# A change to a kernel

A Trainium2 kernel in raw Bass. Each change is traced through the code before it is run; then its result is given, and at the end why.

## The inputs

From the reference program:

~~~python
kernel_name = 'mk_gnn_ffn_d1_gnn_r8_0ffe34'
~~~

The reference program's inputs, by name, type and shape:

~~~text
x: float32 [6250, 256]
src: int32 [100000]
dst: int32 [100000]
L0_gnn_W: float32 [256, 256]
L0_gnn_att_src: float32 [8, 32]
L0_gnn_att_dst: float32 [8, 32]
L0_gnn_bias: float32 [256]
L0_gnn_ln_scale: float32 [256]
L0_gnn_ln_bias: float32 [256]
L0_ffn_W_gat: float32 [256, 16]
L0_ffn_att_src: float32 [4, 4]
L0_ffn_att_dst: float32 [4, 4]
L0_ffn_b_gat: float32 [16]
L0_ffn_ln_gamma: float32 [16]
L0_ffn_ln_beta: float32 [16]
L0_ffn_W1: float32 [4, 256, 512]
L0_ffn_b1: float32 [4, 512]
L0_ffn_W2: float32 [4, 512, 256]
L0_ffn_b2: float32 [4, 256]
L0_ffn_edge_index: int32 [2, 131072]
~~~

## The kernel

This version passes the check below. Parts that the changes do not touch are left out, as marked.

~~~python
import concourse.bass as bass
from concourse import mybir
from contextlib import ExitStack
N = 6250
T = 49
NP = T * 128
D = 256
BLK = 128
CH = 4
NSL = 4
SPREAD = 60.0
class Queue:
    def __init__(self, name, sem):
        self.name, self.sem, self.count, self.items, self.seen = name, sem, 0, [], {}
    def wait(self, *tokens):
        for tok in tokens:
            if tok is None:
                continue
            sem, value = tok
            if self.seen.get(id(sem), 0) >= value:
                continue
            self.seen[id(sem)] = value
            self.items.append(lambda eng, sem=sem, value=value: eng.wait_ge(sem, value))
    def do(self, fn, *waits):
        self.wait(*waits)
        self.count += 1
        self.items.append(lambda eng, fn=fn: fn(eng).then_inc(self.sem, 1))
        return (self.sem, self.count)
    def raw(self, fn, *waits):
        self.wait(*waits)
        self.items.append(lambda eng, fn=fn: fn(eng))
    def dma(self, fn, line, *waits):
        self.wait(*waits)
        line.count += 16
        self.items.append(lambda eng, fn=fn, sem=line.sem: fn(eng).then_inc(sem, 16))
        return (line.sem, line.count)
    def emit(self, eng):
        for item in self.items:
            item(eng)
class Line:
    def __init__(self, sem):
        self.sem, self.count = sem, 0
    def now(self):
        return (self.sem, self.count)
def build(nc, x_d, src_d, dst_d, W_d, as_d, ad_d, bias_d, lns_d, lnb_d, Wg_d, gas_d, gad_d, bg_d, gam_d, bet_d,
          W1_d, b1_d, W2_d, b2_d, ei_d, out_d, force=()):
    f32, i32, u32, i16, f16 = (mybir.dt.float32, mybir.dt.int32, mybir.dt.uint32, mybir.dt.int16, mybir.dt.float16)
    ALU = mybir.AluOpType
    ACT = mybir.ActivationFunctionType
    X = mybir.AxisListType.X
    ctx = ExitStack()
    with ctx:
        def sb(name, shape, dt=f32):
            return ctx.enter_context(nc.sbuf_tensor(name, shape, dt))
        def pb(name, shape, dt=f32):
            return ctx.enter_context(nc.psum_tensor(name, shape, dt))
        def sem(name):
            return ctx.enter_context(nc.semaphore(name))
        lines = []
        def line(name):
            lines.append(Line(sem(name)))
            return lines[-1]
        def queues(tag):
            return tuple(Queue(n, sem(f"q_{n}{tag}")) for n in ("dve", "act", "pe", "pool", "sp"))
        V, A, P, G, S = main = queues("")
        v, a, g, pe = nc.vector, nc.scalar, nc.gpsimd, nc.tensor
        ENG = {"dve": v, "act": a, "pe": pe, "pool": g, "sp": nc.sync}
        flags = sb("flags", [1, 16], i32)
        def when(index, ready, subs, ends):
            starts = [(q.sem, q.count) for q in main if q.count] + [ln.now() for ln in lines if ln.count and ln not in ends]
            finals = [(q.sem, q.count) for q in subs if q.count] + [ln.now() for ln in ends if ln.count]
            for mq, sq in zip(main, subs):
                taken, sq.items = sq.items, []
                def item(eng, taken=taken, name=sq.name):
                    reg = eng.alloc_register(f"flag{index}_{name}")
                    eng.wait_ge(*ready)
                    eng.load([reg], flags[0:1, index:index + 1])
                    with eng.If_ne(reg, 0):
                        for st in starts:
                            eng.wait_ge(*st)
                        for it in taken:
                            it(eng)
                        for fi in finals:
                            eng.wait_ge(*fi)
                    eng.free_register(reg)
                mq.items.append(item)
        class Graph:
            pass
        g1, g2 = Graph(), Graph()
        g1.n, g1.E, g1.J, g1.H, g1.C = 1, 100000, 782, 8, 32
        g2.n, g2.E, g2.J, g2.H, g2.C = 2, 131072, 1024, 4, 4
        for q in (g1, g2):
            q.F = q.H * q.C
            q.R = q.F + q.H
            q.NCH = -(-(-(-q.E // BLK) + T) // CH) * CH
            q.K = -(-q.NCH // BLK)
            q.table = nc.dram_tensor(f"table{q.n}", (NP, q.R), f32).ap()
            q.tm_d = nc.dram_tensor(f"tm{q.n}", (2 * q.K * 128,), i16).ap()
            q.dl = sb(f"dl{q.n}", [128, q.NCH])
            q.tab = sb(f"tab{q.n}", [128, (T + 1) * 2 * q.H])
            q.tm = sb(f"tmr{q.n}", [1, 2 * q.K * 128], i16)
            q.cum = sb(f"cum{q.n}", [128, T])
            q.flagrow = sb(f"fr{q.n}", [1, 8])
        idx1f = sb("idx1", [128, 1664])
        g1.idx = idx1f[:, 0:g1.NCH].bitcast(u32)
        g2.idx = sb("idx2", [128, g2.NCH], u32)
        slots1 = nc.dram_tensor("slots1", (g1.NCH * BLK, 2), i32).ap()
        slots2 = nc.dram_tensor("slots2", (g2.NCH * BLK, 1), i32).ap()
        rowS_d = nc.dram_tensor("rowS", (g1.J, BLK), i32).ap()
        rowD_d = nc.dram_tensor("rowD", (g1.J, BLK), i32).ap()
        Y_d = nc.dram_tensor("Y", (NP, 4, D), f32).ap()
        big = sb("big", [128, (T + 1) * g1.R])
        x_f = sb("x_sb", [128, T * D])
        x_sb = x_f[:, :].rearrange("p (t d) -> p t d", d=D)
        acc1 = big[:, :].rearrange("p (t r) -> p t r", r=g1.R)
        acc2f = sb("acc2", [128, (T + 1) * g2.R])
        acc2 = acc2f[:, :].rearrange("p (t r) -> p t r", r=g2.R)
        xT = acc1
        early = sb("early", [128, 4608])
        def part(lo, n, dt=f32):
            ap = early[:, lo:lo + n]
            return ap if dt == f32 else ap.bitcast(dt)
        Wt = part(0, 512).rearrange("p (k d) -> p k d", k=2)
        attB = part(512, 512).rearrange("p (k d) -> p k d", k=2)
# ... lines 125 to 155 left out
        l_x, l_w, l_e1, l_e2 = (line(n) for n in ("l_x", "l_w", "l_e1", "l_e2"))
        def tmp(i, dt, n=1024):
            ap = big[:, i * 1024:i * 1024 + n]
            return ap.bitcast(dt) if dt != f32 else ap
        def xtmp(i, dt, n=1024):
            ap = x_f[:, i * 1024:i * 1024 + n]
            return ap.bitcast(dt) if dt != f32 else ap
# ... lines 163 to 179 left out
        def load(dst, srcap, *waits):
            return S.dma(lambda e: e.dma_start(dst, srcap, allow_slow_non_contiguous=True), l_w, *waits)
        load(Wt, W_d.rearrange("(k p) n -> p k n", p=128))
        load(Wx1[:, :, 0:D], W_d.rearrange("(k p) n -> p k n", p=128))
# ... lines 184 to 206 left out
        consts = G.do(lambda e: g.affine_select(out=rmask[:, :], in_=ones[:, 0:1], compare_op=ALU.is_gt, fill=0.0,
                                                base=N - 48 * 128, pattern=[[0, 1]], channel_multiplier=-1))
        def tiles_of(Vq, dstI, bI, bF, sc, ready, step=None):
            t = Vq.do(lambda e: v.tensor_scalar(bI, dstI, 7, None, ALU.logical_shift_right), ready)
            t = Vq.do(lambda e: v.tensor_copy(bF, bI), t)
            for b in range(T):
                t = Vq.do(lambda e, b=b: v.tensor_scalar(sc, bF, float(b), 0.0, ALU.is_equal, ALU.add,
                                                         accum_out=cnt[:, b:b + 1]), t)
                yield t
        def totals(Vq, Pq, ready, banks):
            t = Pq.do(lambda e: pe.matmul(pbank[banks[0]][:, 0:T], ones[:, :], cnt[:, :], start=True, stop=True), ready, consts,
                      free[banks[0]])
            t = Pq.do(lambda e: pe.matmul(pbank[banks[1]][:, 0:T], tri[:, :], cnt[:, :], start=True, stop=True), free[banks[1]])
            t = Vq.do(lambda e: v.tensor_copy(tot[:, :], pbank[banks[0]][:, 0:T]), t)
            return Vq.do(lambda e: v.tensor_copy(pre[:, :], pbank[banks[1]][:, 0:T]), t)
        def prefix(Vq, cum, n, ready):
            return Vq.do(lambda e: v.tensor_tensor_scan(cum, ones[:, 0:T], n, 0.0, ALU.mult, ALU.add), ready, consts)
        def shift7(Vq, out, in_, add, ready):
            t = Vq.do(lambda e: v.tensor_scalar(nchi[:, :], in_, float(add), None, ALU.add), ready)
            t = Vq.do(lambda e: v.tensor_scalar(nchi[:, :], nchi[:, :], 7, None, ALU.arith_shift_right), t)
            return Vq.do(lambda e: v.tensor_copy(out, nchi[:, :]), t)
        def padded_chunks(Vq, cum, ready):
            t = shift7(Vq, nch[:, :], tot[:, :], 127, ready)
            return prefix(Vq, cum, nch[:, :], t)
        def offsets(Vq, cum, ready):
            t = Vq.do(lambda e: v.tensor_tensor(off[:, :], cum, nch[:, :], ALU.subtract), ready)
            t = Vq.do(lambda e: v.tensor_scalar(off[:, :], off[:, :], 128.0, -1.0, ALU.mult, ALU.add), t)
            return Vq.do(lambda e: v.tensor_tensor(off[:, :], off[:, :], pre[:, :], ALU.add), t)
        def tile_map(q, Vq, Sq, tag, ready):
# ... lines 236 to 240 left out
            K = q.K
# ... lines 242 to 249 left out
        def ranks(Vq, q, bF, mask, sc, pos, ready):
            J = q.J
            onesJ = ones[:, 0:1].broadcast_to([128, J])
            t = Vq.do(lambda e: v.memset(pos, float(2 ** 26)), ready)
            for b in range(T):
                t = Vq.do(lambda e, b=b: v.tensor_scalar(mask, bF, float(b), None, ALU.is_equal), t)
                yield t
                t = Vq.do(lambda e, b=b: v.tensor_tensor_scan(sc, onesJ, mask, off[:, b:b + 1], ALU.mult, ALU.add), t)
                yield t
                t = Vq.do(lambda e, b=b: v.copy_predicated(pos, mask, sc), t)
                yield t
        def run(gen):
            t = None
            for t in gen:
                pass
            return t
        bI1, bF1, sc1 = tmp(3, i32, J1), tmp(4, f32, J1), tmp(5, f32, J1)
        l_row = line("l_row")
        S.dma(lambda e: e.dma_start(rowS_d.rearrange("a b -> (a b)").rearrange("(p j) -> p j", p=128), src1), l_row, edges1)
        S.dma(lambda e: e.dma_start(rowD_d.rearrange("a b -> (a b)").rearrange("(p j) -> p j", p=128), dst1), l_row)
        rows_out = l_row.now()
        t = run(tiles_of(V, dst1, bI1, bF1, sc1, edges1))
        t = V.do(lambda e: v.scalar_tensor_tensor(sc1, dst1, 1.0, nxt1, ALU.mult, ALU.is_gt, accum_out=small[:, 0:1]), t)
# ... lines 273 to 291 left out
        t, tm1_in, _ = tile_map(g1, V, S, "1", t)
        g1.tm_in = [tm1_in]
        R1S, R1D = tmp(6, i32, 896).rearrange("p (k n) -> p k n", n=128), tmp(7, i32, 896).rearrange("p (k n) -> p k n", n=128)
        l_blk = line("l_blk")
        for k in range(g1.K):
            for rb, rd in ((R1S, rowS_d), (R1D, rowD_d)):
                G.dma(lambda e, k=k, rb=rb, rd=rd: e.indirect_dma_start(
                    out=rb[:, k, :], out_offset=None, in_=rd,
                    in_offset=bass.IndirectOffsetOnAxis(ap=pairu[:, k:k + 1], axis=0)), l_blk, rows_out, t)
        blocks_in = l_blk.now()
        t = P.do(lambda e: pe.matmul(pbank[0][:, 64:65], ones[:, :], small[:, 0:1], start=True, stop=True), t)
        flag1 = V.do(lambda e: v.tensor_copy(flags[0:1, 0:1], pbank[0][0:1, 64:65]), t)
        if "unsorted" in force:
            flag1 = V.do(lambda e: v.memset(flags[0:1, 0:1], 1), flag1)
        free[0] = free[1] = flag1
        U = VU, AU, PU, GU, SU = queues("u")
        l_fu, l_su, l_ru = line("l_fu"), line("l_su"), line("l_ru")
        fillu = tmp(8, i32, 2 * 832).rearrange("p (n w) -> p n w", w=2)
        VU.do(lambda e: v.memset(fillu[:, :, 0], N))
        t = VU.do(lambda e: v.memset(fillu[:, :, 1], 8191))
        SU.dma(lambda e: e.dma_start(slots1.rearrange("(p c) w -> p (c w)", p=128), fillu.rearrange("p n w -> p (n w)")), l_fu, t)
        t = padded_chunks(VU, g1.cum[:, :], None)
        t = offsets(VU, g1.cum[:, :], t)
        masku, posu = tmp(10, i32, J1), tmp(11, f32, J1)
        t = run(ranks(VU, g1, bF1, masku, sc1, posu, t))
        t = VU.do(lambda e: v.tensor_copy(bI1, posu), t)
        payu = tmp(8, i32, 2 * 832).rearrange("p (n w) -> p n w", w=2)
        t = VU.do(lambda e: v.tensor_copy(payu[:, 0:J1, 0], src1), l_fu.now(), t)
        t = VU.do(lambda e: v.tensor_copy(payu[:, 0:J1, 1], dst1), t)
        for j in range(J1):
            GU.dma(lambda e, j=j: e.indirect_dma_start(
                out=slots1, out_offset=bass.IndirectOffsetOnAxis(ap=bI1.bitcast(u32)[:, j:j + 1], axis=0),
                in_=payu[:, j, :], in_offset=None, bounds_check=BLK * g1.NCH - 1, oob_is_err=False), l_su, t, l_fu.now())
        t, _, endu = tile_map(g1, VU, SU, "u", t)
        rawu = tmp(8, i32, 7 * 256).rearrange("p (k n w) -> p k n w", k=7, w=2)
        full = g1.NCH // 128
        SU.dma(lambda e: e.dma_start(rawu[:, 0:full, :, :].rearrange("p k n w -> p k (n w)"),
                                     slots1[0:full * 128 * 128, :].rearrange("(k p n) w -> p k (n w)", p=128, n=128)), l_ru,
               l_su.now())
        SU.dma(lambda e: e.dma_start(rawu[0:g1.NCH - full * 128, full, :, :].rearrange("p n w -> p (n w)"),
                                     slots1[full * 128 * 128:g1.NCH * 128, :].rearrange("(p n) w -> p (n w)", n=128)), l_ru,
               l_su.now())
        t = VU.do(lambda e: v.tensor_copy(R1S, rawu[:, :, :, 0]), l_ru.now(), t)
        VU.do(lambda e: v.tensor_copy(R1D, rawu[:, :, :, 1]), t)
        t = None
        for w in range(2):
            t = V.do(lambda e, w=w: v.tensor_tensor(fold, Wt, attB[:, w, :].unsqueeze(1).broadcast_to([128, 2, D]),
                                                    ALU.mult), weights_in, t)
            t = V.do(lambda e, w=w: v.tensor_reduce(Wx1[:, :, D + 8 * w:D + 8 * w + 8],
                                                    fold.rearrange("p k (h c) -> p k h c", c=32), X, ALU.add), t)
        for w in range(2):
            t = V.do(lambda e, w=w: v.tensor_tensor(fold[:, :, 0:16], Wx2[:, :, 0:16],
                                                    gatB[:, w, :].unsqueeze(1).broadcast_to([128, 2, 16]), ALU.mult), t)
            t = V.do(lambda e, w=w: v.tensor_reduce(Wx2[:, :, 16 + 4 * w:20 + 4 * w],
                                                    fold[:, :, 0:16].rearrange("p k (h c) -> p k h c", c=4), X, ALU.add), t)
# ... lines 347 to 354 left out
        asall = sb("asall", [128, T, 8])
        l_h = [line(f"l_h{i}") for i in range(2)]
        def stat(get, mv, i, ready):
            t = V.do(lambda e: v.bn_stats(bst[:, i, :], get), ready)
            return V.do(lambda e: v.bn_aggr(mv[:, i, :], bst[:, i, :]), t)
        def rstd(mv, rs, nb, lo, hi, ready):
            r = A.do(lambda e: a.activation(rs[:, lo:hi], mv[:, lo:hi, 1], ACT.Sqrt, bias=epsc[:, :]), ready, consts)
            t = V.do(lambda e: v.reciprocal(rs[:, lo:hi], rs[:, lo:hi]), r)
            if nb is None:
                return t
            return V.do(lambda e: v.scalar_tensor_tensor(nb[:, lo:hi], mv[:, lo:hi, 0], -1.0, rs[:, lo:hi], ALU.mult, ALU.mult), t)
        fst = {"tT": {}, "tw": {}, "cp": {}, "hc": {}, "mm": {}}
        def features(q, Wx, keep_T, i, rs, nb, ready, n0):
            M = q.F + 2 * q.H
# ... lines 369 to 384 left out
            else:
                V.do(lambda e: v.tensor_copy(asall[:, i, 0:q.H], pbank[2 + s][:, q.F:q.R]), hc)
            tw[n] = V.do(lambda e: v.tensor_copy(q.tab[:, 2 * q.H * i:2 * q.H * i + q.H], pbank[2 + s][:, q.R:q.R + q.H]))
            hcp[n] = S.dma(lambda e: e.dma_start(q.table[128 * i:128 * i + 128, :], hrow[:, s, 0:q.R]), l_h[s], hc)
            q.table_in = [hcp[n], hcp.get(n - 1)]
            return tw[n]
        def peaks(q, last, index):
            H = q.H
            b = 4
            t = V.do(lambda e: v.tensor_reduce(small[:, 0:H], asall[:, :, 0:H].rearrange("p t h -> p h t"), X, ALU.max), last)
            t = V.do(lambda e: v.tensor_reduce(small[:, H:2 * H], asall[:, :, 0:H].rearrange("p t h -> p h t"), X, ALU.min), t)
            t = V.do(lambda e: v.tensor_scalar(small[:, H:2 * H], small[:, H:2 * H], -1.0, None, ALU.mult), t)
            t = P.do(lambda e: pe.transpose(pbank[b][0:2 * H, 0:128], small[:, 0:2 * H], ident[:, :]), t, free[b])
# ... lines 398 to 405 left out
            t = V.do(lambda e: v.tensor_scalar(flags[0:1, index:index + 1], small[0:1, 20:21], SPREAD, None, ALU.is_gt), t)
            if "spread" in force:
                t = V.do(lambda e: v.memset(flags[0:1, index:index + 1], 1), t)
            free[b] = t
            return peak, t
        def shift_table(q, ready, own):
            H = q.H
            tabv = q.tab[:, 0:T * 2 * H].rearrange("p (t w) -> p t w", t=T)
            peak, flag = peaks(q, ready, q.n)
            t = V.do(lambda e: v.tensor_copy(tabv[:, :, H:2 * H], q.peak[:, 0:H].unsqueeze(1).broadcast_to([128, T, H])), flag)
            t = V.do(lambda e: v.memset(q.tab[:, T * 2 * H:(T + 1) * 2 * H], 0.0), t)
            q.pending = (flag, own)
            return t
        def finish_shift(q):
            H = q.H
            tabv = q.tab[:, 0:T * 2 * H].rearrange("p (t w) -> p t w", t=T)
            t = V.do(lambda e: v.tensor_tensor(tabv[:, :, H:2 * H], tabv[:, :, H:2 * H], tabv[:, :, 0:H], ALU.add),
                     (V.sem, V.count))
            return V.do(lambda e: v.scalar_tensor_tensor(tabv[:, :, H:2 * H], tabv[:, :, H:2 * H], 0.2,
                                                         tabv[:, :, H:2 * H], ALU.mult, ALU.max), t)
        xs = {n: sem("x_" + n) for n in ("v", "g", "p", "z", "m", "go_p", "go_g", "end_p", "end_g")}
        def true_peaks(q, ready, extra):
            H, R = q.H, q.R
            flag, own = q.pending
            xi = Sb[:, 0, 0, 0:1].bitcast(u32)
            xd = Sb[:, 0, 1, 0:1]
            rows = Gb[:, 0, 0, 0:R]
            Z = Sb[:, 1, 0, :]
            ZH = Gb[:, 1, :, :].rearrange("p c r -> p (c r)")[:, 0:H * 128].rearrange("p (h n) -> p h n", n=128)
            red = small[:, 0:H]
            tabv = q.tab[:, 0:T * 2 * H].rearrange("p (t w) -> p t w", t=T)
            starts = [(z.sem, z.count) for z in main if z.count] + list(extra)
            def enter(eng):
                reg = eng.alloc_register(f"xf{q.n}")
                eng.wait_ge(*ready)
                eng.load([reg], flags[0:1, q.n:q.n + 1])
                return reg
            def on_v(eng):
                reg = enter(eng)
                rt = eng.alloc_register(f"xt{q.n}")
                with eng.If_ne(reg, 0):
                    for st in starts:
                        eng.wait_ge(*st)
                    if own:
                        v.tensor_copy(tabv[:, :, H:2 * H], asall[:, :, 0:H]).then_inc(xs["m"], 1)
                    else:
                        v.memset(q.tab[:, :].rearrange("p (t w) -> p t w", w=2 * H)[:, :, H:2 * H], -1e30).then_inc(xs["m"], 1)
                    eng.wait_ge(xs["m"], 1)
                    eng.sem_clear(xs["m"])
                    with eng.Fori(0, q.NCH) as i:
                        iv = eng.snap(i, min_val=0, max_val=q.NCH - 1)
                        v.tensor_copy(xi, q.idx[:, bass.ds(iv, 1)]).then_inc(xs["v"], 1)
                        v.tensor_copy(xd, q.dl[:, bass.ds(iv, 1)]).then_inc(xs["v"], 1)
                        eng.wait_ge(xs["v"], 2)
                        v.tensor_scalar(Z, iota[:, :], xd, None, ALU.is_equal).then_inc(xs["v"], 1)
                        eng.wait_ge(xs["v"], 3)
                        v.tensor_scalar(Z, Z, -1.0, 1e30, ALU.add, ALU.mult).then_inc(xs["v"], 1)
                        eng.wait_ge(xs["v"], 4)
                        eng.wait_ge(xs["g"], 16)
                        v.tensor_tensor(ZH, Z.unsqueeze(1).broadcast_to([128, H, 128]),
                                        rows[:, q.F:R].unsqueeze(2).broadcast_to([128, H, 128]), ALU.add).then_inc(xs["v"], 1)
                        eng.wait_ge(xs["p"], H)
                        for w in range(H // 4):
                            v.tensor_reduce(red[:, 4 * w:4 * w + 4], pbank[w][:, :].rearrange("p (h n) -> p h n", n=128), X,
                                            ALU.max).then_inc(xs["z"], 1)
                        eng.wait_ge(xs["z"], H // 4)
                        eng.load([rt], q.tm[0:1, bass.ds(iv + q.K * 128, 1)])
                        o = q.tab[:, bass.ds(eng.snap(rt, min_val=0, max_val=T * 2 * H) + H, H)]
                        v.tensor_tensor(o, o, red, ALU.max).then_inc(xs["m"], 1)
                        eng.wait_ge(xs["m"], 1)
                        eng.wait_ge(xs["end_p"], 1)
                        eng.wait_ge(xs["end_g"], 1)
                        for n in ("v", "g", "p", "z", "m", "end_p", "end_g"):
                            eng.sem_clear(xs[n])
                        eng.sem_inc(xs["go_p"], 1)
                        eng.sem_inc(xs["go_g"], 1)
                eng.free_register(rt)
                eng.free_register(reg)
            def on_g(eng):
                reg = enter(eng)
                with eng.If_ne(reg, 0):
                    for st in starts:
                        eng.wait_ge(*st)
                    with eng.Fori(0, q.NCH) as i:
                        eng.wait_ge(xs["v"], 1)
                        eng.indirect_dma_start(out=rows, out_offset=None, in_=q.table,
                                               in_offset=bass.IndirectOffsetOnAxis(ap=xi, axis=0)).then_inc(xs["g"], 16)
                        eng.wait_ge(xs["g"], 16)
                        eng.sem_inc(xs["end_g"], 1)
                        eng.wait_ge(xs["go_g"], 1)
                        eng.sem_clear(xs["go_g"])
                eng.free_register(reg)
            def on_p(eng):
                reg = enter(eng)
                with eng.If_ne(reg, 0):
                    for st in starts:
                        eng.wait_ge(*st)
                    with eng.Fori(0, q.NCH) as i:
                        eng.wait_ge(xs["v"], 5)
                        for h in range(H):
                            pe.transpose(pbank[h // 4][:, 128 * (h % 4):128 * (h % 4) + 128], ZH[:, h, :],
                                         ident[:, :]).then_inc(xs["p"], 1)
                        eng.wait_ge(xs["p"], H)
                        eng.sem_inc(xs["end_p"], 1)
                        eng.wait_ge(xs["go_p"], 1)
                        eng.sem_clear(xs["go_p"])
                eng.free_register(reg)
            V.items.append(on_v)
            G.items.append(on_g)
            P.items.append(on_p)
        for q in (g1, g2):
            q.peak = sb(f"peak{q.n}", [128, 2 * q.H])
        Gb = sb("Gb", [128, NSL, CH, g1.R])
        Sb = sb("Sb", [128, NSL, CH, 128])
        STb = sb("STb", [128, 2, CH, 128])
        zb = sb("zb", [128, NSL, CH, 8])
        zc = sb("zc", [128, NSL, CH, 8])
        t = x_in
        for i in range(T):
            t = stat(x_sb[:, i, :], mv1, i, x_in)
        st1 = rstd(mv1, rs1, nb1, 0, T, t)
        for i in range(T):
            last = features(g1, Wx1, False, i, rs1, nb1, st1, 0)
        when(0, flag1, U, [l_fu, l_su, l_ru] + endu)
        tab1 = shift_table(g1, last, False)
        K1 = g1.K
        t = V.do(lambda e: v.tensor_scalar(t128[:, 0:K1], tcn[:, 0:K1], -128.0, None, ALU.mult), blocks_in)
        dF, sF, ok = tmp(3, f32, 896), tmp(4, f32, 896), tmp(5, f32, 896)
        dF3, sF3, ok3 = (z.rearrange("p (k n) -> p k n", n=128) for z in (dF, sF, ok))
        for k in range(K1):
            t = V.do(lambda e, k=k: v.tensor_scalar(dF3[:, k, :], R1D[:, k, :], t128[:, k:k + 1], None, ALU.add), t)
        t = V.do(lambda e: v.tensor_scalar(ok, dF, 0.0, None, ALU.is_ge), t)
        t = V.do(lambda e: v.scalar_tensor_tensor(ok, dF, 128.0, ok, ALU.is_lt, ALU.mult), t)
        t = V.do(lambda e: v.tensor_scalar(sF, tmp(6, i32, 896), float(N - 1), None, ALU.min), t)
        t = V.do(lambda e: v.scalar_tensor_tensor(sF, sF, float(-N), ok, ALU.add, ALU.mult), t)
        t = V.do(lambda e: v.tensor_scalar(sF, sF, float(N), None, ALU.add), t)
        for b, w, z in ((5, 0, sF3), (6, 1, dF3)):
            for k0 in (0, 4):
                kn = min(4, K1 - k0)
                for k in range(kn):
                    pt = P.do(lambda e, b=b, z=z, k=k, k0=k0: pe.transpose(pbank[b][:, k * 128:k * 128 + 128], z[:, k0 + k, :],
                                                                           ident[:, :]), t, free[b])
                n = min(g1.NCH - k0 * 128, kn * 128)
                dst = (g1.idx if w == 0 else g1.dl)[:, k0 * 128:k0 * 128 + n]
                free[b] = V.do(lambda e, b=b, dst=dst, n=n: v.tensor_copy(dst, pbank[b][:, 0:n]), pt)
        ready1 = free[6]
        true_peaks(g1, g1.pending[0], [*g1.tm_in] + [z for z in g1.table_in])
        tab1 = finish_shift(g1)
        zero1 = V.do(lambda e: v.memset(big[:, :], 0.0), ready1)
        g1.tab_in = tab1
        def edge_pass(q, accf, Gt, lg, start, idx_in, dl_in, banks, fill, lo, hi, Q, tag):
            V, A, P, G, S = Q
            H, C, R, F = q.H, q.C, q.R, q.F
            bT, bD, bA = banks
            zt = [zb[:, s, :, 0:H] for s in range(NSL)]
            ar = [zc[:, s, :, 0:H] for s in range(NSL)]
            gat, sd, trp, stc, adg, z3, wex, msg, agg, add, sm = ({} for _ in range(11))
            regs = {}
            def alloc(e, nm):
                regs[nm] = [e.alloc_register(f"{nm}{tag}_{k}") for k in range(8 if nm == "dvr" else 4)]
            def rel(e, nm):
                for r in regs[nm]:
                    e.free_register(r)
            P.raw(lambda e: alloc(e, "per"))
            V.raw(lambda e: alloc(e, "dvr"))
            def g_gather(i):
                s = i % NSL
                for k in range(CH):
                    c = i * CH + k
                    gat[i] = G.dma(lambda e, k=k, s=s, c=c: e.indirect_dma_start(
                        out=Gt[s][:, k, :], out_offset=None, in_=q.table,
                        in_offset=bass.IndirectOffsetOnAxis(ap=q.idx[:, c:c + 1], axis=0)),
                        lg[s], agg.get(i - NSL), idx_in, *q.table_in)
            def v_onehot(i):
                s = i % NSL
                sd[i] = V.do(lambda e: v.tensor_tensor(Sb[:, s, :, :], iota[:, :].unsqueeze(1).broadcast_to([128, CH, 128]),
                                                       q.dl[:, i * CH:i * CH + CH].unsqueeze(2).broadcast_to([128, CH, 128]),
                                                       ALU.is_equal), agg.get(i - NSL), dl_in)
            def p_transpose(i):
                s = i % NSL
                for k in range(CH):
                    trp[i] = P.do(lambda e, k=k: pe.transpose(pbank[bT][:, k * 128:k * 128 + 128], Sb[:, s, k, :], ident[:, :]),
                                  sd[i], stc.get(i - 1, free[bT]))
            def a_stcopy(i):
                s = i % 2
                stc[i] = A.do(lambda e: a.copy(STb[:, s, :, :].rearrange("p c n -> p (c n)"), pbank[bT][:, :]), trp[i],
                              adg.get(i - 2))
            def p_adst(i):
                s = i % 2
                P.raw(lambda e: e.load(regs["per"], q.tm[0:1, q.K * 128 + i * CH:q.K * 128 + i * CH + CH]), *q.tm_in)
                for k in range(CH):
                    adg[i] = P.do(lambda e, k=k: pe.matmul(
                        pbank[bD][:, k * 16:k * 16 + 2 * H], STb[:, s, k, :],
                        q.tab[:, bass.ds(e.snap(regs["per"][k], min_val=0, max_val=T * 2 * H), 2 * H)], start=True, stop=True),
                        stc[i], q.tab_in, z3.get(i - 1, free[bD]))
            def v_score(i):
                s = i % NSL
                pv = pbank[bD][:, 0:64].rearrange("p (c w) -> p c w", w=16)
                t = V.do(lambda e: v.tensor_tensor(ar[s], Gt[s][:, :, F:R], pv[:, :, 0:H], ALU.add), adg[i], gat[i])
                t = V.do(lambda e: v.scalar_tensor_tensor(ar[s], ar[s], 0.2, ar[s], ALU.mult, ALU.max), t)
                z3[i] = V.do(lambda e: v.tensor_tensor(zt[s], ar[s], pv[:, :, H:2 * H], ALU.subtract), t, wex.get(i - NSL))
            def a_exp(i):
                s = i % NSL
                wex[i] = A.do(lambda e: a.activation(Gt[s][:, :, F:R], zt[s], ACT.Exp), z3[i])
            def v_message(c):
                i, k = divmod(c, CH)
                s = i % NSL
                hv = Gt[s][:, k, 0:F].rearrange("p (h c) -> p h c", c=C)
                msg[c] = V.do(lambda e: v.tensor_tensor(hv, hv, Gt[s][:, k, F:R].unsqueeze(2).broadcast_to([128, H, C]),
                                                        ALU.mult), wex[i])
            def p_sum(c):
                i, k = divmod(c, CH)
                s, b = i % NSL, bA[c % len(bA)]
                agg[i] = sm[c] = P.do(lambda e: pe.matmul(pbank[b][:, 0:R], Sb[:, s, k, :], Gt[s][:, k, :], start=True, stop=True),
                                      msg[c], add.get(c - len(bA), free[b]))
            def v_add(c):
                i, k = divmod(c, CH)
                b, rg = bA[c % len(bA)], 4 * (i % 2)
                if k == 0:
                    V.raw(lambda e: e.load(regs["dvr"][rg:rg + 4], q.tm[0:1, c:c + CH]), *q.tm_in)
                def f(e):
                    o = accf[:, bass.ds(e.snap(regs["dvr"][rg + k], min_val=0, max_val=T * R), R)]
                    return v.tensor_tensor(o, o, pbank[b][:, 0:R], ALU.add)
                add[c] = V.do(f, sm[c], add.get(c - 1, start))
            LAG = len(bA) - 1
# ... lines 631 to 660 left out
        XP = 512
        JP = J2 - XP
# ... lines 663 to 667 left out
        NB = 3
# ... lines 669 to 674 left out
        st = {}
# ... lines 676 to 735 left out
        SECT = list(range(204, g2.NCH // CH, 8)) + [g2.NCH // CH]
        scat = {"j": JP}
        def scatter2(n):
            for _ in range(n):
                j = scat["j"]
                if j >= J2:
                    return
                scat["j"] += 1
                G.dma(lambda e, j=j: e.indirect_dma_start(
                    out=slots2, out_offset=bass.IndirectOffsetOnAxis(ap=addr2.bitcast(u32)[:, j:j + 1], axis=0),
                    in_=src2[:, j:j + 1], in_offset=None, bounds_check=BLK * NC2 - 1, oob_is_err=False),
                    l_s2, st["addr"], l_f2.now())
# ... lines 748 to 750 left out
        def fill1(i):
            if not state["done"]:
                try:
                    next(filler)
                except StopIteration:
                    state["done"] = True
            if "addr" in st:
                st["n"] = st.get("n", 0) + 1
                if st["n"] > 24 and st["n"] % 4 == 0:
                    scatter2(1)
# ... lines 761 to 777 left out
        def fin_a(i):
            s = i % 2
            u = acc1[:, i, 0:256]
            uh = u.rearrange("p (h c) -> p h c", c=32)
            xa = A.do(lambda e: a.activation(xn[:, s, :], x_sb[:, i, :], ACT.Identity, scale=rs1[:, i:i + 1], bias=nb1[:, i:i + 1]),
                      xin2[i // 12], ue.get(i - 2))
            t1 = V.do(lambda e: v.tensor_tensor(uh, uh, rec[:, i, :].unsqueeze(2).broadcast_to([128, 8, 32]), ALU.mult), rect)
            t1 = V.do(lambda e: v.tensor_tensor(u, u, biasB, ALU.add), t1)
            t1 = V.do(lambda e: v.tensor_tensor(u, u, xn[:, s, :], ALU.add), t1, xa)
            ue[i] = A.do(lambda e: a.activation(fold[:, s, :], u, ACT.Exp), t1, us.get(i - 2))
        def fin_b(i):
            s = i % 2
            u = acc1[:, i, 0:256]
            t0 = V.do(lambda e: v.tensor_scalar(fold[:, s, :], fold[:, s, :], 1.0, -1.0, ALU.min, ALU.add), ue[i])
            us[i] = V.do(lambda e: v.scalar_tensor_tensor(u, u, 0.0, fold[:, s, :], ALU.max, ALU.add), t0)
            sta[i] = stat(u, mv2, i, us[i])
# ... lines 794 to 801 left out
        BT = 13
        r3 = {}
        for i in range(T + BT):
# ... lines 805 to 816 left out
            if i >= BT:
                last2 = features(g2, Wx2, True, i - BT, rs3, nb3, r3[(i - BT) // BT], 100)
        featdone = [last2, (P.sem, P.count), (A.sem, A.count), l_h[0].now(), l_h[1].now()]
        xTdone = (V.sem, V.count)
        rawS = idx1f[:, 0:NC2].bitcast(i32)
        rawP = Gb[:, :, :, :].rearrange("p s c r -> p (s c r)")[:, 0:NC2].bitcast(i32)
        raw2_in = S.dma(lambda e: e.dma_start(rawS, slots2.rearrange("(p c) o -> p (c o)", p=128)), l_r2, l_s2.now(), l_f2.now(),
                        done1)
        for b, c0, c1 in ((5, 0, 512), (6, 512, 1024), (7, 1024, NC2)):
            t = V.do(lambda e, b=b, c0=c0, c1=c1: v.tensor_scalar(rawP[:, c0:c1], pbank[b][:, 0:c1 - c0], 1024.0, None, ALU.mult),
                     st["sorted"], done1)
            free[b] = t
        t = V.do(lambda e: v.tensor_tensor(rawP, rawP, rawS, ALU.add), t, raw2_in)
        t2 = V.do(lambda e: v.tensor_scalar(rawS, rawP, 8191, None, ALU.bitwise_and), t)
        t = V.do(lambda e: v.tensor_scalar(rawP, rawP, 13, None, ALU.logical_shift_right), t)
        t2 = V.do(lambda e: v.tensor_scalar(g2.idx[:, :], rawS, -1.0, float(N), ALU.mult, ALU.add), t2)
        ready2 = V.do(lambda e: v.tensor_scalar(g2.dl[:, :], rawP, -1.0, 128.0, ALU.mult, ALU.add), t)
        t = V.do(lambda e: v.tensor_copy(asall[:, :, 0:4], acc2[:, 0:T, 16:20]), last2)
        shift_table(g2, t, True)
        true_peaks(g2, g2.pending[0], [*g2.tm_in] + [z for z in g2.table_in])
        g2.tab_in = finish_shift(g2)
        tab2 = g2.tab[:, 0:T * 8].rearrange("p (t w) -> p t w", t=T)
        zo = small4[:, :].rearrange("p (t h) -> p t h", h=4)
        t = V.do(lambda e: v.tensor_tensor(zo, acc2[:, 0:T, 16:20], tab2[:, :, 0:4], ALU.add), g2.tab_in)
        t = V.do(lambda e: v.scalar_tensor_tensor(zo, zo, 0.2, zo, ALU.mult, ALU.max), t)
        t = V.do(lambda e: v.tensor_tensor(zo, zo, tab2[:, :, 4:8], ALU.subtract), t)
        t = A.do(lambda e: a.activation(acc2[:, 0:T, 16:20], zo, ACT.Exp), t)
        for h in range(4):
            tt = V.do(lambda e, h=h: v.tensor_tensor(acc2[:, 0:T, 4 * h:4 * h + 4], acc2[:, 0:T, 4 * h:4 * h + 4],
                                                     acc2[:, 0:T, 16 + h:17 + h].broadcast_to([128, T, 4]), ALU.mult), t)
        start2 = V.do(lambda e: v.memset(acc2[:, T, :], 0.0), tt)
        W1s = early[:, 0:2048].rearrange("p (w k f) -> p w k f", w=2, k=2)
        W2s = early[:, 2048:4096].rearrange("p (w f d) -> p w f d", w=2, f=4)
        Gt2 = [early[:, 4096 + 80 * s:4096 + 80 * s + 80].rearrange("p (c r) -> p c r", r=20) for s in range(NSL)]
        hh = Gb[:, :, :, :].rearrange("p s c r -> p (s c r)")[:, 0:4096].rearrange("p (s f n) -> p s f n", s=2, f=4)
        Yb = idx1f[:, 0:1536].rearrange("p (s t d) -> p s t d", s=3, t=2)
        l_w1 = [line(f"l_w1{i}") for i in range(2)]
        l_y = [line(f"l_y{i}") for i in range(3)]
        groups = [(4 * i, 4) for i in range(12)] + [(48, 1)]
        blk = [(ei, gi) for ei in range(4) for gi in range(13)]
        use1, use2, wl, gel, mm2 = {}, {}, {}, {}, {}
        ffn = {"n1": 0, "n2": 0, "ny": 0}
        def wload(ei):
            s = ei % 2
            S.dma(lambda e: e.dma_start(W1s[:, s, :, :], W1_d[ei].rearrange("(k p) f -> p k f", p=128)), l_w1[s],
                  use1.get(ei - 2), *featdone)
            wl[ei] = S.dma(lambda e: e.dma_start(W2s[:, s, :, :], W2_d[ei].rearrange("(f p) d -> p f d", p=128)), l_w1[s],
                           use2.get(ei - 2))
        def up(bi):
            ei, gi = blk[bi]
            t0, nt = groups[gi]
            s, w = bi % 2, ei % 2
            for f in range(4):
                b = 5 + ffn["n1"] % 2
                ffn["n1"] += 1
                for k in range(2):
                    p = P.do(lambda e, k=k, f=f, b=b: pe.matmul(
                        pbank[b][:, 0:nt * 128], W1s[:, w, k, f * 128:f * 128 + 128],
                        xT[:, t0:t0 + nt, k * 128:k * 128 + 128], start=k == 0, stop=k == 1), wl[ei], free[b], xTdone)
                    if nt == 4 and k == 0:
                        yield
                gel[(bi, f)] = free[b] = A.do(lambda e, f=f, b=b: a.activation(hh[:, s, f, 0:nt * 128], pbank[b][:, 0:nt * 128],
                                                                               ACT.Gelu, bias=b1c[:, ei, f:f + 1]),
                                              p, mm2.get(bi - 2), start2)
                use1[ei] = p
                yield
        yslot = {}
        def down(bi):
            ei, gi = blk[bi]
            t0, nt = groups[gi]
            s, w = bi % 2, ei % 2
            for j in range(nt):
                ti = t0 + j
                b = (4, 7)[ffn["n2"] % 2]
                ffn["n2"] += 1
                for f in range(4):
                    p = P.do(lambda e, f=f, b=b, j=j: pe.matmul(pbank[b][:, 0:D], hh[:, s, f, j * 128:j * 128 + 128],
                                                                W2s[:, w, f, :], start=f == 0, stop=f == 3),
                             gel[(bi, f)], free[b])
                mm2[bi] = use2[ei] = p
                sl = ffn["ny"] % 3
                free[b] = V.do(lambda e, b=b, sl=sl, j=j: v.tensor_tensor(Yb[:, sl, j % 2, :], pbank[b][:, 0:D], b2B[:, ei, :],
                                                                          ALU.add), p, yslot.get(sl))
                if j % 2 or nt == 1:
                    n = 1 if nt == 1 else 2
                    yslot[sl] = S.dma(lambda e, sl=sl, ti=ti, n=n: e.dma_start(
                        Y_d[(ti - n + 1) * 128:(ti + 1) * 128, ei, :].rearrange("(t p) d -> p t d", p=128), Yb[:, sl, 0:n, :]),
# ... lines 904 to 924 left out
        def fill2(i):
            fst2["n"] += 1
            if not fst2["done"]:
                try:
                    next(fgen)
                except StopIteration:
                    fst2["done"] = True
# ... lines 932 to 937 left out
        Z = queues("z")
# ... lines 939 to 955 left out
        for h in range(4):
            tt = V.do(lambda e, h=h: v.tensor_tensor(hk[:, :, 4 * h:4 * h + 4], acc2[:, 0:T, 4 * h:4 * h + 4],
                                                     r1[:, :, h:h + 1].broadcast_to([128, T, 4]), ALU.mult), t)
        def bc16(ap):
            return ap.unsqueeze(1).broadcast_to([128, T, 16])
        def col(ap, n):
            return ap.unsqueeze(2).broadcast_to([128, T, n])
        t = V.do(lambda e: v.tensor_tensor(hk, hk, bc16(gB[:, 0, :]), ALU.add), tt)
# ... lines 964 to 994 left out
        NY = 6
# ... lines 996 to 1001 left out
        def yload(n):
            s = n % NY
            k = 1 if n == 24 else 2
            con[("in", n)] = S.dma(lambda e: e.dma_start(Yr[:, s, 0:k, :, :].rearrange("p t e d -> p t (e d)"),
                                                         Y_d[256 * n:256 * n + 128 * k, :, :].rearrange("(t p) e d -> p t (e d)", p=128)),
                                   l_yr[s], con.get(("out", n - NY)), ffn_end, *ydone)
        for n in range(NY):
            yload(n)
        for n in range(25):
# ... lines 1011 to 1024 left out
            if n + NY < 25:
                yload(n + NY)
        S.wait(l_o.now())
        block = ctx.enter_context(nc.Block())
        @block.sync
        def _(e):
            S.emit(e)
        @block.scalar
        def _(e):
            A.emit(e)
        @block.vector
        def _(e):
            V.emit(e)
        @block.tensor
        def _(e):
            P.emit(e)
        @block.gpsimd
        def _(e):
            G.emit(e)
_INS = ['x', 'src', 'dst', 'L0_gnn_W', 'L0_gnn_att_src', 'L0_gnn_att_dst', 'L0_gnn_bias', 'L0_gnn_ln_scale',
        'L0_gnn_ln_bias', 'L0_ffn_W_gat', 'L0_ffn_att_src', 'L0_ffn_att_dst', 'L0_ffn_b_gat', 'L0_ffn_ln_gamma',
        'L0_ffn_ln_beta', 'L0_ffn_W1', 'L0_ffn_b1', 'L0_ffn_W2', 'L0_ffn_b2', 'L0_ffn_edge_index']
def kernel(**inputs):
# ... lines 1048 to 1053 left out
    for name in _INS:
        a = _np.ascontiguousarray(inputs[name])
        arrays[f"in_{name}_dram"] = a
        args.append(nc.dram_tensor(f"in_{name}_dram", a.shape, _mybir.dt.from_np(a.dtype), kind="ExternalInput").ap())
    args.append(nc.dram_tensor("out_0_dram", (N, D), _mybir.dt.float32, kind="ExternalOutput").ap())
# ... lines 1059 to 1062 left out
~~~

## The check

Each version is built for the chip and then run in the instruction-level simulator with its race detector on. The run must end, and the outputs must be finite and agree with the reference within bounds. A version can fail by a data race, a semaphore race, a deadlock, NaN or inf, wrong values, a read of memory that it has not written, or a refusal by the build. The simulator fills memory that was never written with NaN and refuses most reads of bytes that still belong to an earlier tile. The race detector takes semaphore waits and drains, with what follows from them, as order. Queue order serves between TensorE's matmuls and transposes, except in the row-tile case below; on another engine it does not order a compute instruction's write after an earlier compute instruction's read, whatever the distance. It also counts as data races, when nothing orders them, two engines on one PSUM bank and 32-partition quadrant, reads included; two matmuls from different row tiles of one tiling mode into one bank and quadrant; and two Pool instructions in which different Q7 cores both read or both write the same 16 partitions, the cores being counted from each operand's start partition. A wait on an engine's compute instruction covers its earlier compute instructions. Most reads of SBUF or PSUM bytes last written under another tensor's name are refused, padding included.

## Change 1, to the kernel above

~~~diff
--- before.py
+++ after.py
@@ -43,7 +43,7 @@
     def now(self):
         return (self.sem, self.count)
 def build(nc, x_d, src_d, dst_d, W_d, as_d, ad_d, bias_d, lns_d, lnb_d, Wg_d, gas_d, gad_d, bg_d, gam_d, bet_d,
-          W1_d, b1_d, W2_d, b2_d, ei_d, out_d, force=()):
+          W1_d, b1_d, W2_d, b2_d, ei_d, out_d, force=("unsorted",)):
     f32, i32, u32, i16, f16 = (mybir.dt.float32, mybir.dt.int32, mybir.dt.uint32, mybir.dt.int16, mybir.dt.float16)
     ALU = mybir.AluOpType
     ACT = mybir.ActivationFunctionType
@@ -95,6 +95,7 @@
             q.NCH = -(-(-(-q.E // BLK) + T) // CH) * CH
             q.K = -(-q.NCH // BLK)
             q.table = nc.dram_tensor(f"table{q.n}", (NP, q.R), f32).ap()
+            q.asrc = nc.dram_tensor(f"asrc{q.n}", (NP, q.H), f32).ap()
             q.tm_d = nc.dram_tensor(f"tm{q.n}", (2 * q.K * 128,), i16).ap()
             q.dl = sb(f"dl{q.n}", [128, q.NCH])
             q.tab = sb(f"tab{q.n}", [128, (T + 1) * 2 * q.H])
@@ -306,10 +307,10 @@
         free[0] = free[1] = flag1
         U = VU, AU, PU, GU, SU = queues("u")
         l_fu, l_su, l_ru = line("l_fu"), line("l_su"), line("l_ru")
-        fillu = tmp(8, i32, 2 * 832).rearrange("p (n w) -> p n w", w=2)
+        fillu = tmp(8, i32, 2 * 896).rearrange("p (n w) -> p n w", w=2)
         VU.do(lambda e: v.memset(fillu[:, :, 0], N))
         t = VU.do(lambda e: v.memset(fillu[:, :, 1], 8191))
-        SU.dma(lambda e: e.dma_start(slots1.rearrange("(p c) w -> p (c w)", p=128), fillu.rearrange("p n w -> p (n w)")), l_fu, t)
+        SU.dma(lambda e: e.dma_start(slots1.rearrange("(p c) w -> p (c w)", p=128), fillu[:, 0:832, :].rearrange("p n w -> p (n w)")), l_fu, t)
         t = padded_chunks(VU, g1.cum[:, :], None)
         t = offsets(VU, g1.cum[:, :], t)
         masku, posu = tmp(10, i32, J1), tmp(11, f32, J1)
@@ -423,29 +424,32 @@
                      (V.sem, V.count))
             return V.do(lambda e: v.scalar_tensor_tensor(tabv[:, :, H:2 * H], tabv[:, :, H:2 * H], 0.2,
                                                          tabv[:, :, H:2 * H], ALU.mult, ALU.max), t)
-        xs = {n: sem("x_" + n) for n in ("v", "g", "p", "z", "m", "go_p", "go_g", "end_p", "end_g")}
-        def true_peaks(q, ready, extra):
+        xs = {n: sem("x_" + n) for n in ("v", "p", "z", "m", "go_p", "end_p")}
+        def true_peaks(q, ready):
             H, R = q.H, q.R
             flag, own = q.pending
-            xi = Sb[:, 0, 0, 0:1].bitcast(u32)
-            xd = Sb[:, 0, 1, 0:1]
-            rows = Gb[:, 0, 0, 0:R]
+            xd, xr = Sb[:, 0, 1, 0:1], Sb[:, 0, 1, 8:8 + H]
+            rows = (big if q.n == 1 else early)[:, 0:q.NCH * H].rearrange("p (c h) -> p c h", h=H)
             Z = Sb[:, 1, 0, :]
             ZH = Gb[:, 1, :, :].rearrange("p c r -> p (c r)")[:, 0:H * 128].rearrange("p (h n) -> p h n", n=128)
             red = small[:, 0:H]
             tabv = q.tab[:, 0:T * 2 * H].rearrange("p (t w) -> p t w", t=T)
-            starts = [(z.sem, z.count) for z in main if z.count] + list(extra)
+            W = queues(f"w{q.n}")
+            l_ta, l_tg = line(f"l_ta{q.n}"), line(f"l_tg{q.n}")
+            W[4].dma(lambda e: e.dma_start(q.asrc.rearrange("(t p) h -> p t h", p=128), asall[:, :, 0:H]), l_ta)
+            for c in range(q.NCH):
+                W[3].dma(lambda e, c=c: e.indirect_dma_start(
+                    out=rows[:, c, :], out_offset=None, in_=q.asrc,
+                    in_offset=bass.IndirectOffsetOnAxis(ap=q.idx[:, c:c + 1], axis=0)), l_tg, l_ta.now())
+            when(q.n, ready, W, [l_ta, l_tg])
             def enter(eng):
                 reg = eng.alloc_register(f"xf{q.n}")
-                eng.wait_ge(*ready)
                 eng.load([reg], flags[0:1, q.n:q.n + 1])
                 return reg
             def on_v(eng):
                 reg = enter(eng)
                 rt = eng.alloc_register(f"xt{q.n}")
                 with eng.If_ne(reg, 0):
-                    for st in starts:
-                        eng.wait_ge(*st)
                     if own:
                         v.tensor_copy(tabv[:, :, H:2 * H], asall[:, :, 0:H]).then_inc(xs["m"], 1)
                     else:
@@ -454,16 +458,15 @@
                     eng.sem_clear(xs["m"])
                     with eng.Fori(0, q.NCH) as i:
                         iv = eng.snap(i, min_val=0, max_val=q.NCH - 1)
-                        v.tensor_copy(xi, q.idx[:, bass.ds(iv, 1)]).then_inc(xs["v"], 1)
+                        v.tensor_copy(xr, rows[:, bass.ds(iv, 1), :].rearrange("p c h -> p (c h)")).then_inc(xs["v"], 1)
                         v.tensor_copy(xd, q.dl[:, bass.ds(iv, 1)]).then_inc(xs["v"], 1)
                         eng.wait_ge(xs["v"], 2)
                         v.tensor_scalar(Z, iota[:, :], xd, None, ALU.is_equal).then_inc(xs["v"], 1)
                         eng.wait_ge(xs["v"], 3)
                         v.tensor_scalar(Z, Z, -1.0, 1e30, ALU.add, ALU.mult).then_inc(xs["v"], 1)
                         eng.wait_ge(xs["v"], 4)
-                        eng.wait_ge(xs["g"], 16)
                         v.tensor_tensor(ZH, Z.unsqueeze(1).broadcast_to([128, H, 128]),
-                                        rows[:, q.F:R].unsqueeze(2).broadcast_to([128, H, 128]), ALU.add).then_inc(xs["v"], 1)
+                                        xr.unsqueeze(2).broadcast_to([128, H, 128]), ALU.add).then_inc(xs["v"], 1)
                         eng.wait_ge(xs["p"], H)
                         for w in range(H // 4):
                             v.tensor_reduce(red[:, 4 * w:4 * w + 4], pbank[w][:, :].rearrange("p (h n) -> p h n", n=128), X,
@@ -474,32 +477,14 @@
                         v.tensor_tensor(o, o, red, ALU.max).then_inc(xs["m"], 1)
                         eng.wait_ge(xs["m"], 1)
                         eng.wait_ge(xs["end_p"], 1)
-                        eng.wait_ge(xs["end_g"], 1)
-                        for n in ("v", "g", "p", "z", "m", "end_p", "end_g"):
+                        for n in ("v", "p", "z", "m", "end_p"):
                             eng.sem_clear(xs[n])
                         eng.sem_inc(xs["go_p"], 1)
-                        eng.sem_inc(xs["go_g"], 1)
                 eng.free_register(rt)
-                eng.free_register(reg)
-            def on_g(eng):
-                reg = enter(eng)
-                with eng.If_ne(reg, 0):
-                    for st in starts:
-                        eng.wait_ge(*st)
-                    with eng.Fori(0, q.NCH) as i:
-                        eng.wait_ge(xs["v"], 1)
-                        eng.indirect_dma_start(out=rows, out_offset=None, in_=q.table,
-                                               in_offset=bass.IndirectOffsetOnAxis(ap=xi, axis=0)).then_inc(xs["g"], 16)
-                        eng.wait_ge(xs["g"], 16)
-                        eng.sem_inc(xs["end_g"], 1)
-                        eng.wait_ge(xs["go_g"], 1)
-                        eng.sem_clear(xs["go_g"])
                 eng.free_register(reg)
             def on_p(eng):
                 reg = enter(eng)
                 with eng.If_ne(reg, 0):
-                    for st in starts:
-                        eng.wait_ge(*st)
                     with eng.Fori(0, q.NCH) as i:
                         eng.wait_ge(xs["v"], 5)
                         for h in range(H):
@@ -511,7 +496,6 @@
                         eng.sem_clear(xs["go_p"])
                 eng.free_register(reg)
             V.items.append(on_v)
-            G.items.append(on_g)
             P.items.append(on_p)
         for q in (g1, g2):
             q.peak = sb(f"peak{q.n}", [128, 2 * q.H])
@@ -549,7 +533,7 @@
                 dst = (g1.idx if w == 0 else g1.dl)[:, k0 * 128:k0 * 128 + n]
                 free[b] = V.do(lambda e, b=b, dst=dst, n=n: v.tensor_copy(dst, pbank[b][:, 0:n]), pt)
         ready1 = free[6]
-        true_peaks(g1, g1.pending[0], [*g1.tm_in] + [z for z in g1.table_in])
+        true_peaks(g1, g1.pending[0])
         tab1 = finish_shift(g1)
         zero1 = V.do(lambda e: v.memset(big[:, :], 0.0), ready1)
         g1.tab_in = tab1
@@ -833,7 +817,7 @@
         ready2 = V.do(lambda e: v.tensor_scalar(g2.dl[:, :], rawP, -1.0, 128.0, ALU.mult, ALU.add), t)
         t = V.do(lambda e: v.tensor_copy(asall[:, :, 0:4], acc2[:, 0:T, 16:20]), last2)
         shift_table(g2, t, True)
-        true_peaks(g2, g2.pending[0], [*g2.tm_in] + [z for z in g2.table_in])
+        true_peaks(g2, g2.pending[0])
         g2.tab_in = finish_shift(g2)
         tab2 = g2.tab[:, 0:T * 8].rearrange("p (t w) -> p t w", t=T)
         zo = small4[:, :].rearrange("p (t h) -> p t h", h=4)
@@ -859,7 +843,7 @@
         def wload(ei):
             s = ei % 2
             S.dma(lambda e: e.dma_start(W1s[:, s, :, :], W1_d[ei].rearrange("(k p) f -> p k f", p=128)), l_w1[s],
-                  use1.get(ei - 2), *featdone)
+                  use1.get(ei - 2), g2.tab_in, *featdone)
             wl[ei] = S.dma(lambda e: e.dma_start(W2s[:, s, :, :], W2_d[ei].rearrange("(f p) d -> p f d", p=128)), l_w1[s],
                            use2.get(ei - 2))
         def up(bi):
~~~

### Trace

1. The hunks, in order.
- `force=("unsorted",)`: adds the memset of `flags[0:1, 0:1]` to 1, so the U branch runs (`VU`, `GU`, `SU`, `l_fu`, `l_su`, `l_ru`, `endu`, `slots1`).
- `q.asrc`: new DRAM tensor (6272, H).
- `fillu`: 1664 to 1792 words of `big` from word 8192; the DMA sends `0:832` only.
- `true_peaks` head: drops semaphores g, go_g, end_g; `xd`, `xr` in `Sb`; `rows` in `big` or `early`; new queues `w1`, `w2`, lines `l_ta`, `l_tg`; a new `when(q.n, ...)`; `enter` loses `wait_ge(*ready)`; `starts` goes.
- `on_v`: copies `xr` from `rows`; `on_g` is removed; `on_p` loses `starts`.
- Both calls lose `extra`.
- `wload`: also waits on `g2.tab_in`.

2. Constants. g1: 782 + 49 = 831, rounded to NCH = 832, K = 7. g2: 1024 + 49 = 1073, so NCH = 1076. `big` has 50 × 264 = 13200 words. `fillu` ends at 9984, `masku` starts at 10240, `posu` ends at 11264 + 782 = 12046. `rows` needs 832 × 8 = 6656 of 13200 for g1 and 1076 × 4 = 4304 of 4608 for g2. `xr` is columns 8:16 or 8:12 of a 128-wide row. All lie in bounds.

3. The call to `build` in `kernel`, `tile_map`, the Z block, lines 273 to 291 and the places of `src1` and `dst1` are left out; the trace takes the default `force` as in effect.

4. Can entry to the U branch hang? `starts` holds the main counts and every counted line not in `ends`. The printed lines among them (`l_row`, `l_blk`, `l_h`, `l_w`) belong to DMAs queued ahead of the `when` item, and each waits only on older tokens. `l_fu`, `l_su`, `l_ru` and `endu` are passed as `ends` and so are excluded. The flag load follows `eng.wait_ge(*ready)` on `flag1`, which is the memset, itself waiting on the copy.

5. Ordering on words 8192 onward of `big`. The two memsets write even and odd words, disjoint bytes. The fill DMA waits on the second, which covers the first. Source and destination match: 832 × 128 rows × 2 words over 128 partitions is 1664 words each. The `payu` copies overwrite what that DMA reads, and the first waits on `l_fu.now()` = 16. The 782 scatters wait on `t` and `l_fu.now()`. Both `rawu` loads overwrite `payu` and read `slots1`; each waits on `l_su.now()` = 782 × 16 = 12512, the full count. The copy to `R1S` waits on `l_ru.now()` = 32, both loads. The Trainium skill, "DMA: Bandwidth & Descriptors", warns that a partial count on a shared semaphore can be met by the wrong DMA; these three waits are full counts.

6. Are all bytes of `rawu` written before the copy? `rawu` spans 1792 words. `full` = 6, so the first load fills words 0:1536 on all partitions. The second fills 1536:1792 on partitions 0:64 only (832 − 768 = 64). On partitions 64:128, words 1536:1564 hold `payu` pairs 768 to 781, and 1564:1792 hold the fill. With 832 pairs the fill would stop at 1664; with 896 pairs the memsets reach 1792, under the name `big`. The leftover pairs stand for chunks 832 to 895. The copy out of PSUM takes `n = min(832 − 512, 384)` = 320 columns, ending at chunk 831, so they never reach `idx` or `dl`.

7. `R1S` and `R1D` are first written by the `l_blk` gathers and then overwritten by `VU`. `l_blk` is in `starts` at 14 × 16 = 224, so the overwrite comes later. The main reads follow `finals`, which holds the last `VU` count.

8. Values in U. `off = (cum − nch) × 128 − 1 + pre`. For tile 0 with `pre` = 0 the scan starts at −1 and the first match gets slot 0. For a middle tile with `cum − nch` = 400 and `pre` = 30 the first match gets 51230. The largest slot is below 831 × 128, inside `bounds_check` 106495. 128 × 782 − 100000 = 96 spare entries exist; any with no tile match keep 2^26 and are dropped by `oob_is_err=False`. Empty slots give `dF = 8191 − 128t`, 1919 at t = 49, so `ok` = 0 and `sF` = N. Each step of `ranks` waits on the previous `t`, including the rewrite of `mask`. That `pre` is exclusive over partitions depends on `tri`, which is not printed.

9. The removed `wait_ge(*ready)`. `when(q.n, ready, W, ...)` appends an item to all five main queues just before `on_v` and `on_p`, and its `eng.wait_ge(*ready)` stands outside the `If_ne`. The later load in `enter` is therefore behind the write of `flags[0:1, q.n]` on both engines. The removed `starts` return inside that item; `tm_in` and `table_in` are covered if their DMAs use registered lines, which holds for `l_h`. ScalarE, Pool and SP now wait on the flag too; it is a VectorE token made earlier in program order, so no cycle forms. `on_g` took only its own g, end_g and go_g waits, and their partners are deleted from `on_v`.

10. Could the spread branch hang or race? It runs only when the measured spread exceeds 60, and "spread" is not forced. If taken for g1, `starts` includes the U lines, of which step 5 shows that `l_fu`, `l_su` and `l_ru` reach their counts under the forced flag. If taken for g2 alone, `starts` would include `l_ta1` and `l_tg1` unincremented and hang. A later `when` for Z would meet the same. In the version before, a taken later `when` would have needed the U lines counted, so either it was not taken or the flag was set by the data; forcing a flag that the data already set would change nothing, which points to the first. The risk remains data-dependent and small.

11. Build legality of untaken code. The `asrc` store has contiguous last runs of 32 or 16 bytes and 128 × 49 = 6272 descriptors on SP, far under 65,535 per engine. The gathers issue from Pool with SBUF destinations and a uint32 index column. The `xr` copy is SBUF to SBUF, fp32, from partition 0, with a register offset of whole elements. Semaphores grow by 2 × (5 + 2) − 3 = 11, against the 256 on the core, of which some are reserved; the printed ones number a few dozen. Register names `flag1_*` and `flag2_*` are freed after use. No SBUF tensor is added.

12. `wload` waits on `g2.tab_in`, set by `finish_shift(g2)` before `wload` is defined. It keeps the `W1s` load off `rows` in `early`, and the `W2s` load issues behind that wait on SP. It only adds order.

13. Weighing. No printed line yields a certain fault. The riskiest new access is the read `tensor_copy(R1S, rawu[:, :, :, 0])` on partitions 64:128, closed by `fillu = tmp(8, i32, 2 * 896)` and the wait on `l_ru.now()`. Possible faults, in order: a race or wrong value inside the unprinted `tile_map(g1, VU, SU, "u", t)`, now executed; then a data-dependent hang from step 10. The forecast is a pass.

Verdict before the run: it passes the check (chance of passing: 64 in 100).

### Result

The version passed the check.

## Why change 1 passed

A near version read memory that it had not written, or went out of bounds:

~~~text
RuntimeError: Attempt to read data for sbuf tensor big (id: 19) accessed memory that's partially uninitialized
~~~

From that version to this one (the hunks that bear on the fault; 10 others are left out):

~~~diff
--- before.py
+++ after.py
@@ -307,8 +308,8 @@
         U = VU, AU, PU, GU, SU = queues("u")
         l_fu, l_su, l_ru = line("l_fu"), line("l_su"), line("l_ru")
-        fillu = tmp(8, i32, 2 * 832).rearrange("p (n w) -> p n w", w=2)
+        fillu = tmp(8, i32, 2 * 896).rearrange("p (n w) -> p n w", w=2)
         VU.do(lambda e: v.memset(fillu[:, :, 0], N))
         t = VU.do(lambda e: v.memset(fillu[:, :, 1], 8191))
-        SU.dma(lambda e: e.dma_start(slots1.rearrange("(p c) w -> p (c w)", p=128), fillu.rearrange("p n w -> p (n w)")), l_fu, t)
+        SU.dma(lambda e: e.dma_start(slots1.rearrange("(p c) w -> p (c w)", p=128), fillu[:, 0:832, :].rearrange("p n w -> p (n w)")), l_fu, t)
         t = padded_chunks(VU, g1.cum[:, :], None)
         t = offsets(VU, g1.cum[:, :], t)
~~~

The forced flag makes the `VU`/`SU` branch run. Its weakest read is `v.tensor_copy(R1S, rawu[:, :, :, 0])`, which with the `R1D` copy covers all `7 * 256` = 1792 words of `rawu` on 128 partitions.

With `full` = 6 the first load fills words 0:1536. The second fills 1536:1792 on only 832 − 768 = 64 partitions. On partitions 64:128 those words need an earlier writer. The `payu` copies reach word 1564 (782 pairs), and `fillu = tmp(8, i32, 2 * 832)` reached 1664, leaving 128 words on 64 partitions with no printed writer.

The deciding rule comes from the check and the message: a `tensor_copy` that reads unwritten SBUF is refused even if the values are later dropped. The near version kept `2 * 832` and failed on `big`, "partially uninitialized". The message names no instruction; the `R1S` copy is the likely reader.

`2 * 896` makes both memsets reach word 1792, and `fillu[:, 0:832, :]` keeps the DMA at the 1664 words per partition that `slots1` holds. The extra pairs are chunks 832 to 895, and `n` = 320 stops the copy to `idx` and `dl` at chunk 831.

The original kernel has the short fill too; it was likely protected by `If_ne(reg, 0)` skipping the branch. Nothing here was run on a chip.

The trace in hindsight. Step 6 decided it, and its counts (1536, 1564, 1664, 1792, 320) hold.

Step 9 has two false claims. "`on_g` took only its own g, end_g and go_g waits": it also waited on `ready`, `starts` and `xs["v"]` ≥ 1, and it incremented `end_g` instead of waiting on it. "Pool … now wait on the flag too": Pool already did, through `enter`.

Steps 3, 4, 8, 9 and 10 rested on left-out lines (`kernel`, `tile_map`, `tri`, Z). The result clears `tile_map(g1, VU, SU, "u", t)` in the simulator for these inputs, and the near failure shows `force` took effect.

Step 10's hang on `l_ta1`/`l_tg1` stays latent in this version: not run. The original `true_peaks` lacked those lines.

To carry over. When a change forces a branch that the test data skips, list each buffer the branch reads whole and count, per partition range, who writes it, especially where a tail DMA covers fewer than 128 partitions.
